# A change to a kernel

A Trainium2 kernel in raw Bass. Each change is traced through the code before it is run; then its result is given, and at the end why.

## The inputs

From the reference program:

~~~python
kernel_name = 'mk_seq_postln_d2_jaxref_r8_aa3fa8'
~~~

The reference program's inputs, by name, type and shape:

~~~text
L0_attn_x: float32 [4, 512, 128]
L0_attn_W_dkv: float32 [128, 32]
L0_attn_W_uk: float32 [32, 512]
L0_attn_W_uv: float32 [32, 512]
L0_attn_W_dq: float32 [128, 64]
L0_attn_W_uq: float32 [64, 512]
L0_attn_W_qr: float32 [64, 256]
L0_attn_W_kr: float32 [128, 32]
L0_attn_W_out: float32 [512, 128]
L0_attn_idx_wq: float32 [128, 256]
L0_attn_idx_wk: float32 [128, 64]
L0_attn_idx_w: float32 [4]
L0_attn_raw_delta: float32 [16]
L0_ffn_input_ids: int32 [2, 64]
L0_ffn_gate_w: float32 [16, 128]
L0_ffn_gate_b: float32 [16]
L0_ffn_w13: float32 [16, 128, 128]
L0_ffn_w2: float32 [16, 128, 64]
L0_ffn_w13_s: float32 [128, 128]
L0_ffn_w2_s: float32 [128, 64]
L1_attn_in_proj_w: float32 [512, 128]
L1_attn_conv_w: float32 [256, 1, 4]
L1_attn_conv_b: float32 [256]
L1_attn_x_proj_w: float32 [40, 256]
L1_attn_dt_proj_w: float32 [256, 8]
L1_attn_dt_proj_b: float32 [256]
L1_attn_A_log: float32 [256, 16]
L1_attn_D: float32 [256]
L1_attn_out_proj_w: float32 [128, 256]
L1_ffn_wg: float32 [128, 8]
L1_ffn_W: float32 [8, 128, 128]
L1_ffn_b: float32 [8, 128]
~~~

## The kernel

This version passes the check below. Parts that the changes do not touch are left out, as marked.

~~~python
from contextlib import ExitStack, contextmanager
import numpy as np
import concourse.bass as bass
from concourse import mybir
F32 = mybir.dt.float32
F16 = mybir.dt.float16
BF16 = mybir.dt.bfloat16
U32 = mybir.dt.uint32
ALU = mybir.AluOpType
ACT = mybir.ActivationFunctionType
AX = mybir.AxisListType
B, L, D = 4, 512, 128
P = 128
NT = L // P
NH, DH, DR, DC, DQ = 8, 64, 32, 32, 64
HALF = DR // 2
NIH = 4
TOPK, LW = 96, 64
NREM = TOPK - LW
NCOL = P // 4
SCALE = float(DH + DR) ** -0.5
NEG_TOP = -3.0e38
NEG = -1.0e30
NE, INTER, TOP_E = 16, 64, 4
# ... lines 25 to 31 left out
class Signal:
    def __init__(self, sem, per, unit=1, first=0):
        self.sem, self.per, self.unit, self.first, self.k = sem, per, unit, first, 0
    def up(self):
        self.k = self.k % self.per + 1
        return self.unit
    def now(self, b):
        return self.at(b, self.k)
    def at(self, b, k):
        row, ahead = b if isinstance(b, tuple) else (b, 0)
# ... lines 42 to 47 stand in the diff
    with ExitStack() as ctx:
        def sb(name, shape, dt=F32):
            return ctx.enter_context(nc.sbuf_tensor(name, shape, dt))
        def semaphore(name):
            return ctx.enter_context(nc.semaphore(name))
        def signal(name, per, unit=1, first=0):
            s = Signal(semaphore(name), per, unit, first)
            signals[name] = s
            return s
        signals = {}
        bank = [ctx.enter_context(nc.psum_tensor(f"bank{n}", [P, 512], F32)) for n in range(8)]
# ... lines 59 to 72 left out
        def w(name):
            return piece(W, at128, name)
        def wh(name):
            return piece(WH, at64, name)
        def co(name):
            return piece(CO, atc, name)
        def once(name):
# ... lines 80 to 86 stand in the diff
        WQ = sb("WQ", [64, 2, 256])
        WVO = sb("WVO", [P, 2, D])
# ... lines 89 to 98 left out
        XT = sb("XT", [P, L])
        KI = sb("KI", [P, L])
        KT = sb("KT", [P, L])
        QI = sb("QI", [P, 2, L])
        CQ = sb("CQ", [64, L])
        table = sb("table", [P, NT, 64])
        tparts = sb("tparts", [P, NT, 3, 64], BF16)
        prev_c = sb("prev_c", [64, 3, DC])
        relu_s = sb("relu_s", [P, NIH, 448])
        score = sb("score", [P, 2, 448])
# ... lines 109 to 134 stand in the diff
        PBD = sb("PBD", [P, 8, 4, 4, NH])
        RO = sb("RO", [P, 8, 34])
        RB = sb("RB", [P, NH, 34])
        PL = relu_s[:, 0:2, :].rearrange("p a (b c) -> p (a b) c", b=2)
        PLT1 = sb("PLT1", [TOPK, 4, P])
        PLT2 = sb("PLT2", [P, 4, P])
        ml = sb("ml", [P, NH])
        nml = sb("nml", [P, NH])
        ll = sb("ll", [P, NH])
        mj = sb("mj", [P, NH])
        dm = sb("dm", [P, 2, NH])
# ... lines 146 to 149 left out
        On = sb("On", [P, 2, NH, DC])
# ... lines 151 to 157 left out
        XRT = sb("XRT", [P, L])
        Y2 = sb("Y2", [P, NT, D])
        r8 = sb("r8", [P, NT, 8])
# ... lines 161 to 167 stand in the diff
        rt = HT[:, 0:6 * NT * NE].rearrange("p (k n e) -> p k n e", k=6, n=NT)
        req = SG[:, 1, 0:NT * NE * TOP_E].rearrange("p (n e k) -> p n e k", n=NT, e=NE)
        XP = sb("XP", [P, 2, L + DCONV - 1])
        SZ = sb("SZ", [P, 2, L])
# ... lines 172 to 177 stand in the diff
        dt_x, dt_a, dt_b, dt_c = (big[:, k, :, :] for k in range(4))
        ez, eu = big[:, 0, :, :], big[:, 1, :, :]
        BC = sb("BC", [P, ROWS_AHEAD, 2, L])
# ... lines 181 to 190 left out
        SG_turn = (SG, G[:, :, :].rearrange("p (k n) c -> p k (n c)", k=2))
        HT_turn = (HT[:, :], KI[:, :])
# ... lines 193 to 198 stand in the diff
        s_later = semaphore("later_weights_loaded")
        set_v = Signal(semaphore("setup_vector"), SET_VEC)
        s_seta = semaphore("setup_scalar")
        s_setp = semaphore("setup_tensor")
        hold_dve, hold_pe = semaphore("hold_vector"), semaphore("hold_tensor")
# ... lines 204 to 209 left out
        vec = signal("vector_step", PER["vec"])
        vec2 = signal("vector_step_rest", PER["vec2"])
        vec_k = signal("vector_step_keys", PER["vec_k"])
        act_s = signal("scalar_step", PER["act"])
        act_k = signal("scalar_step_keys", PER["act_k"])
        act2 = signal("scalar_step_rest", PER["act2"])
# ... lines 216 to 225 left out
        ix_ps = signal("index_scores_in_psum", 4 * NT)
        ix_relu = signal("index_relu_ready", 4 * NT)
        ix_used = signal("index_relu_used", 4 * NT)
        q_ps = signal("q_in_psum", NT)
        q_sp = signal("q_logs_ready", NT)
        q_rows = signal("q_rows_ready", NT)
# ... lines 232 to 241 stand in the diff
        gt_ok = signal("picked_keys_ready", 4 * NT)
        sr_ps = signal("picked_scores_in_psum", NT)
# ... lines 244 to 248 left out
        pbd_ps = signal("picked_probs_spread_in_psum", NT)
# ... lines 250 to 256 left out
        pl_ok = signal("local_probs_ready", 2 * NT)
        pt_ps = signal("local_probs_t_in_psum", 2 * NT)
        pt_sb = signal("local_probs_t_in_sbuf", 2 * NT)
# ... lines 260 to 359 left out
        def _(sp):
            def load(b):
                sp.dma_start(X[:, :, :], x[b].rearrange("(n p) d -> p n d", p=P)).then_inc(x_in.sem, x_in.up())
            def keys(b):
                for _ in range(KEY_PHASES):
                    yield
            def tiles(b, last=False):
                if not last:
                    sp.wait_ge(x_copied.sem, x_copied.at(b, 1))
# ... lines 369 to 375 stand in the diff
                    sp.wait_ge(psum_ok.sem, psum_ok.at(b, i + 1))
                    sp.wait_ge(ro_sb.sem, ro_sb.at(b, i + 1))
                    to = scr[i % 2].rearrange("(b x a) (h e) -> a b h x e", b=4, a=4, h=NH)
                    for a in range(4):
                        for bb in range(4):
                            p0 = 32 * a + 8 * bb
                            sp.dma_start(to[a, bb], RO[p0:p0 + 8, :, :]).then_inc(ro_st.sem, ro_st.up())
                    sp.wait_ge(ro_st.sem, ro_st.at(b, 16 * (i + 1)))
                    if i >= 1:
                        sp.wait_ge(on_ok.sem, on_ok.at(b, i))
                    sp.dma_start(RB[:, :, :].rearrange("p h e -> p (h e)"), scr[i % 2]).then_inc(rb_in.sem, rb_in.up())
# ... lines 387 to 390 left out
            def rest(b, alone=False):
                sp.wait_ge(rest_done.sem, rest_done.at(b, 0))
                for _ in range(ROUTE_PHASES - 1):
                    yield
                sp.wait_ge(ct_sb.sem, ct_sb.at(b, 1))
                sp.dma_start(comb_rows, CT[:, :]).then_inc(ct_st.sem, ct_st.up())
                sp.wait_ge(ct_st.sem, ct_st.at(b, 1))
                for e in range(2):
                    src = comb_rows.rearrange("(p e) t -> e p t", e=2)[e].unsqueeze(0).to_broadcast([64, NE // 2, L])
                    sp.dma_start(CB[64 * e:64 * e + 64, :, :], src).then_inc(cb_sb.sem, cb_sb.up())
# ... lines 401 to 403 left out
                sp.wait_ge(xd_sb.sem, xd_sb.at(b, 1))
                sp.dma_start(bc_rows, XD[DTR:DTR + 2 * DS, :]).then_inc(xd_st.sem, xd_st.up())
                sp.wait_ge(xd_st.sem, xd_st.at(b, 1))
                for n in range(DS):
# ... lines 408 to 411 left out
                    if n >= ROWS_AHEAD:
                        sp.wait_ge(dBu_ok.sem, dBu_ok.at(b, n - ROWS_AHEAD + 1))
# ... lines 414 to 437 left out
        def _(pe):
            mm = pe.matmul
# ... lines 440 to 453 left out
            def keys(b):
                pe.wait_ge(x_in.sem, x_in.at(b, 1))
                pe.sem_inc(hold_pe, 1)
# ... lines 457 to 461 left out
                if isinstance(b, tuple):
                    pe.wait_ge(ro_sb.sem, ro_sb.at(b[0], NT))
                    pe.wait_ge(g_sb.sem, g_sb.at(b[0], 4 * NT))
                    pe.wait_ge(gt_ok.sem, gt_ok.at(b[0], 4 * NT))
                mm(bank[1][:, :], w("wk2"), XT[:, :], start=True, stop=True).then_inc(proj_ps.sem, proj_ps.up())
                mm(bank[2][:, :], w("wq")[:, 0:P], XT[:, :], start=True, stop=True).then_inc(proj_ps.sem, proj_ps.up())
                mm(bank[3][:, :], w("wq")[:, P:2 * P], XT[:, :], start=True, stop=True).then_inc(proj_ps.sem, proj_ps.up())
                pe.wait_ge(proj_sb.sem, proj_sb.at(b, 1))
                mm(bank[1][0:64, :], w("dq"), XT[:, :], start=True, stop=True).then_inc(proj_ps.sem, proj_ps.up())
# ... lines 471 to 479 left out
                pe.sem_inc(hold_pe, 1)
# ... lines 481 to 483 left out
                yield
            def tiles(b):
# ... lines 486 to 508 stand in the diff
                                 QB[:, 2 * p:2 * p + 2, :, :].rearrange("p h k c -> p (h k c)"))
                    m.then_inc(qT_ps.sem, qT_ps.up())
# ... lines 511 to 533 left out
                    def local_turn(g):
                        pe.wait_ge(pl_ok.sem, pl_ok.at(b, 2 * i + g + 1))
                        if g == 1:
                            pe.wait_ge(pt_sb.sem, pt_sb.at(b, 2 * i + 1))
                        pe.sem_inc(hold_pe, 1)
# ... lines 539 to 543 left out
                    def local_out(g):
                        pe.wait_ge(pt_sb.sem, pt_sb.at(b, 2 * i + g + 1))
# ... lines 546 to 548 left out
                        pe.sem_inc(hold_pe, 1)
# ... lines 550 to 556 left out
                    def local_rows(g):
                        pe.wait_ge(lt_sb.sem, lt_sb.at(b, 2 * i + g + 1))
                        pe.sem_inc(hold_pe, 1)
# ... lines 560 to 569 left out
                    yield
                    local_out(0)
# ... lines 572 to 627 stand in the diff
                        for kind in range(3):
                            m = mm(bank[0][32 * a:32 * a + 32, 32 * xx:32 * xx + 32],
                                   QBD[:, kind, t, :, :].rearrange("p b h -> p (b h)"), GT[:, kind, t, :],
                                   start=(kind == 0), stop=(kind == 2))
# ... lines 632 to 635 left out
                    pe.sem_inc(hold_pe, 1)
                    of_bb = ident.rearrange("p (a b h) -> p b a h", a=4, b=4)
# ... lines 638 to 641 left out
                    m.then_inc(pbd_ps.sem, pbd_ps.up())
                    pe.wait_ge(pbd_ok.sem, pbd_ok.at(b, i + 1))
                    pe.sem_inc(hold_pe, 1)
# ... lines 645 to 657 left out
            def turn_rows(b, k):
# ... lines 659 to 662 left out
                pe.sem_inc(hold_pe, 1)
# ... lines 664 to 802 left out
        def _(act):
# ... lines 804 to 810 left out
            def keys(b):
                act.wait_ge(xt_ps.sem, xt_ps.at(b, 1))
                A(XT[:, :], bank[0][:, :], ACT.Copy).then_inc(xt_sb.sem, xt_sb.up())
                yield
                for k, dst in enumerate((KI[:, :], QI[:, 0, :], QI[:, 1, :], CQ[:, :])):
                    act.wait_ge(proj_ps.sem, proj_ps.at(b, k + 1))
                    src = bank[1][0:64, :] if k == 3 else bank[1 + k][:, :]
                    A(dst, src, ACT.Copy).then_inc(proj_sb.sem, proj_sb.up())
                act.wait_ge(kv_ps.sem, kv_ps.at(b, 1))
                kr = bank[0][:, 0:256].rearrange("p (n c) -> p n c", n=NT)[:, :, 32:64]
                softplus_logs(b, act_k, kr, [kr_e[:, s, :, :] for s in range(3)], kr_sp)
                yield
                act.wait_ge(kt_ps.sem, kt_ps.at(b, 1))
                A(KT[:, :], bank[1][:, :], ACT.Copy).then_inc(kt_sb.sem, kt_sb.up())
                yield
            def tiles(b):
# ... lines 827 to 837 stand in the diff
                    softplus_logs(b, act_s, bank[0][:, 0:256], [q_e[:, s, :] for s in range(3)], q_sp)
                    yield
                    act.wait_ge(qa_ok.sem, qa_ok.at(b, i + 1))
                    A(QS[:, :, 0:HALF], QA[:, :, 1, HALF:DR], ACT.Copy)
                    A(QS[:, :, HALF:DR], QA[:, :, 1, 0:HALF], ACT.Copy, scale=-1.0).then_inc(qs_ok.sem, qs_ok.up())
# ... lines 843 to 847 left out
                    A(QBT[:, :, :].rearrange("p a c -> p (a c)"), bank[2][:, :], ACT.Copy).then_inc(qT_sb.sem, qT_sb.up())
                    if i == 0:
                        act.wait_ge(qT_ps.sem, qT_ps.at(b, 2))
                        A(QAT[:, :, :].rearrange("p a c -> p (a c)"), bank[3][:, :], ACT.Copy).then_inc(qT_sb.sem, qT_sb.up())
                    yield
                    def local_probs(g):
# ... lines 854 to 861 left out
                        m.then_inc(pl_ok.sem, pl_ok.up())
                    def local_out_t(g):
# ... lines 864 to 866 left out
                        A(OLT[:, g, :], bank[4][:, 256 + P * g:256 + P * (g + 1)], ACT.Copy).then_inc(lt_sb.sem, lt_sb.up())
                    def local_keys(g):
# ... lines 869 to 874 left out
                        A(PLT2[:, :, :].rearrange("p a c -> p (a c)"), bank[1][:, :], ACT.Copy).then_inc(pt_sb.sem, pt_sb.up())
                    local_probs(0)
                    yield
                    if i >= 1:
                        act.wait_ge(oT_ps.sem, oT_ps.at(b, i))
                        A(OT[:, :, :].rearrange("p a c -> p (a c)"), bank[4][:, 256:512], ACT.Copy).then_inc(oT_sb.sem, oT_sb.up())
# ... lines 881 to 886 left out
                    def spread_query():
                        act.wait_ge(qt_ok.sem, qt_ok.at(b, i + 1))
                        if i >= 1:
                            act.wait_ge(sr_ps.sem, sr_ps.at(b, i))
# ... lines 891 to 911 stand in the diff
                        yield
                    yield
                    act.wait_ge(sr_d.sem, sr_d.at(b, i + 1))
                    A(PR[:, :, :], SRd[:, :, :], ACT.Exp, scale=SCALE).then_inc(pr_ok.sem, pr_ok.up())
                    yield
                    act.wait_ge(pbd_ps.sem, pbd_ps.at(b, i + 1))
                    for bb in range(4):
                        m = A(PBD[32 * bb:32 * bb + 32, :, :, bb, :],
                              bank[0][32 * bb:32 * bb + 32, 256:512].rearrange("p (x a h) -> p x a h", x=8, a=4), ACT.Copy)
# ... lines 921 to 926 left out
                    A(RO[:, :, 0:DC], bank[1][:, 0:256].rearrange("p (x c) -> p x c", x=8), ACT.Copy).then_inc(ro_sb.sem, ro_sb.up())
                    yield
            def merges(b):
# ... lines 930 to 933 left out
                A(OT[:, :, :].rearrange("p a c -> p (a c)"), bank[4][:, 256:512], ACT.Copy).then_inc(oT_sb.sem, oT_sb.up())
                yield
            def norm_scale(b, k):
                act.wait_ge(var_ok.sem, var_ok.at(b, k))
                A(lnv[:, :], mv[:, :, 1], ACT.Ln, bias=eps[:, :]).then_inc(act2.sem, act2.up())
                act.wait_ge(act2.sem, act2.at(b, act2.k))
# ... lines 940 to 942 left out
            def rest(b, alone=False):
                def sigmoid_logs(src, dst, done):
                    A(dst, src, ACT.Abs).then_inc(act2.sem, act2.up())
                    act.wait_ge(act2.sem, act2.now(b))
                    A(dst, dst, ACT.Exp, scale=-1.0).then_inc(act2.sem, act2.up())
                    act.wait_ge(act2.sem, act2.now(b))
# ... lines 949 to 1052 left out
        def _(pool):
# ... lines 1054 to 1087 left out
        def _(dve):
            TT, TS, STT, CP = dve.tensor_tensor, dve.tensor_scalar, dve.scalar_tensor_tensor, dve.tensor_copy
# ... lines 1090 to 1126 left out
            def merge_a(b, i):
                dve.wait_ge(rb_in.sem, rb_in.at(b, i + 1))
                TT(mj[:, :], ml[:, :], RB[:, :, 32], ALU.max).then_inc(vec.sem, vec.up())
                dve.wait_ge(vec.sem, vec.now(b))
# ... lines 1131 to 1133 left out
            def merge_b(b, i):
# ... lines 1135 to 1137 left out
                TT(den[:, 1, :], RB[:, :, 33], em[:, 1, :], ALU.mult).then_inc(vec.sem, vec.up())
                dve.wait_ge(vec.sem, vec.now(b))
                TT(den[:, 2, :], den[:, 0, :], den[:, 1, :], ALU.add).then_inc(vec.sem, vec.up())
                dve.wait_ge(vec.sem, vec.now(b))
                dve.reciprocal(den[:, 3, :], den[:, 2, :]).then_inc(vec.sem, vec.up())
                dve.wait_ge(vec.sem, vec.now(b))
                TT(fac[:, :, :], em[:, :, :], den[:, 3, :].unsqueeze(1).to_broadcast([P, 2, NH]), ALU.mult).then_inc(vec.sem, vec.up())
                dve.wait_ge(vec.sem, vec.now(b))
                TT(On[:, 0, :, :], bank[4][:, 0:256].rearrange("p (h c) -> p h c", h=NH),
                   fac[:, 0, :].unsqueeze(2).to_broadcast([P, NH, DC]), ALU.mult)
                TT(On[:, 1, :, :], RB[:, :, 0:DC], fac[:, 1, :].unsqueeze(2).to_broadcast([P, NH, DC]), ALU.mult).then_inc(vec.sem, vec.up())
                dve.wait_ge(vec.sem, vec.now(b))
                TT(On[:, 0, :, :], On[:, 0, :, :], On[:, 1, :, :], ALU.add).then_inc(on_ok.sem, on_ok.up())
                dve.wait_ge(on_ok.sem, on_ok.now(b))
            def merge_c(b, i):
                dve.wait_ge(at_ps.sem, at_ps.at(b, i + 1))
                dve.wait_ge(x_copied.sem, x_copied.at(b, 1))
                TT(Y1[:, i, :], bank[4][:, 0:P], Y1[:, i, :], ALU.add).then_inc(at_used.sem, at_used.up())
            def tiles(b):
                def rotate(dst, src, n, cos, sin, tc, tsn, done):
                    for s, tmp in ((cos, tc), (sin, tsn)):
                        m = TT(tmp.rearrange("p n (k c) -> p n k c", k=2), src.rearrange("p n (k c) -> p n k c", k=2),
                               s.unsqueeze(1).unsqueeze(1).to_broadcast([P, n, 2, HALF]), ALU.mult)
                    m.then_inc(vec.sem, vec.up())
                    dve.wait_ge(vec.sem, vec.now(b))
# ... lines 1163 to 1185 stand in the diff
                    CP(QA[:, :, 0, :], bank[0][:, 256:512].rearrange("p (h c) -> p h c", h=NH))
                    CP(QB[:, :, 0, :], bank[0][:, 256:512].rearrange("p (h c) -> p h c", h=NH))
# ... lines 1188 to 1204 stand in the diff
                            m = dve.tensor_reduce(ml[:, 4 * g + k:4 * g + k + 3:2],
                                                  bank[2 + k][:, :].rearrange("p (h c) -> p h c", h=2)[:, :, c0:224],
                                                  AX.X, ALU.max)
                        m.then_inc(vec.sem, vec.up())
                        dve.wait_ge(vec.sem, vec.now(b))
# ... lines 1210 to 1228 stand in the diff
                    yield
                    yield
                    if i >= 1:
                        dve.wait_ge(qbd_ok.sem, qbd_ok.at(b, i))
                    dve.wait_ge(qs_ok.sem, qs_ok.at(b, i + 1))
# ... lines 1234 to 1246 stand in the diff
                            dve.wait_ge(ro_ps.sem, ro_ps.at(b, i))
                        picked = bank[2 + c % 2][:, :].rearrange("p (k t j) -> p k t j", k=2, t=8)
                        TT(GT[:, 1:3, 8 * c:8 * c + 8, :], picked[:, 1:2, :, :].to_broadcast([P, 2, 8, 32]),
# ... lines 1250 to 1261 stand in the diff
                    if i == 0:
                        TT(SR[:, :, :], sp_, co("rmask"), ALU.add).then_inc(vec.sem, vec.up())
                        dve.wait_ge(vec.sem, vec.now(b))
                        sp_ = SR[:, :, :]
                    else:
                        dve.wait_ge(ro_st.sem, ro_st.at(b, 16 * i))
# ... lines 1268 to 1277 stand in the diff
                yield
                merge_b(b, NT - 1)
                yield
            def norm_sums(b, Y):
                dve.sem_inc(hold_dve, 1)
# ... lines 1283 to 1286 left out
                dve.sem_inc(hold_dve, 1)
# ... lines 1288 to 1297 left out
            def close(b):
                dve.wait_ge(at_ps.sem, at_ps.at(b, NT))
                dve.wait_ge(x_copied.sem, x_copied.at(b, 1))
                TT(Y1[:, NT - 1, :], bank[4][:, 0:P], Y1[:, NT - 1, :], ALU.add).then_inc(at_used.sem, at_used.up())
# ... lines 1302 to 1305 left out
            def rest(b, alone=False):
# ... lines 1307 to 1309 left out
                TS(rt[:, 1, :, :], rt[:, 0, :, :], 1.0, None, ALU.add).then_inc(vec2.sem, vec2.up())
# ... lines 1311 to 1313 left out
                TT(rt[:, 3, :, :], rt[:, 2, :, :], w("gb").unsqueeze(1).to_broadcast([P, NT, NE]), ALU.add).then_inc(vec2.sem, vec2.up())
# ... lines 1315 to 1505 left out
                dve.tensor_reduce(csum[:, :], mk[:, :, :].rearrange("p n e -> p e n"), AX.X, ALU.add).then_inc(vec2.sem, vec2.up())
                dve.wait_ge(vec2.sem, vec2.now(b))
                TT(cum[:, :], cum[:, :], csum[:, :], ALU.add).then_inc(vec2.sem, vec2.up())
                dve.wait_ge(vec2.sem, vec2.now(b))
                CP(cum_bf[:, :], cum[:, :]).then_inc(vec2.sem, vec2.up())
# ... lines 1511 to 1513 left out
                TT(Y2[:, :, :], bank[7][:, :].rearrange("p (n d) -> p n d", n=NT), XR[:, :, :], ALU.add).then_inc(vec2.sem, vec2.up())
                dve.wait_ge(vec2.sem, vec2.now(b))
                for i in range(NT):
                    for k in range(2):
                        dve.wait_ge(e_ps.sem, e_ps.at(b, 2 * i + k + 1))
                        for e in range(4):
                            done = e_used if e == 3 else vec2
                            STT(out=Y2[:, i, :], in0=bank[5 + k][:, e * P:(e + 1) * P], scalar=gate[:, i, 4 * k + e:4 * k + e + 1],
                                in1=Y2[:, i, :], op0=ALU.mult, op1=ALU.add).then_inc(done.sem, done.up())
# ... lines 1523 to 1533 left out
            dve.memset(eps[:, :], EPS)
            dve.memset(ones_bf[:, :], 1.0)
# ... lines 1536 to 1542 stand in the diff
            CP(WQ[:, 0, :], wh("qr"))
            dve.wait_ge(s_seta, 2)
            TS(Aneg[:, :, :], Aneg[:, :, :], -1.0, None, ALU.mult).then_inc(set_v.sem, set_v.up())
            dve.wait_ge(set_v.sem, set_v.k)
            TS(dl[:, 1, :], dl[:, 0, :], 1.0, None, ALU.add).then_inc(set_v.sem, set_v.up())
# ... lines 1548 to 1550 left out
            TS(dl[:, 3, :], dl[:, 2, :], -2.0 * np.pi, np.pi, ALU.mult, ALU.add).then_inc(set_v.sem, set_v.up())
            dve.wait_ge(set_v.sem, set_v.k)
            TS(dl[:, 3, :], dl[:, 3, :], 3.1415925, -3.1415925, ALU.min, ALU.max).then_inc(set_v.sem, set_v.up())
# ... lines 1554 to 1562 left out
            TS(dl[:, 7, :], dl[:, 4, :], -1.0, None, ALU.mult).then_inc(set_v.sem, set_v.up())
# ... lines 1564 to 1573 left out
            TT(trig[:, 1, :, :], trig[:, 1, :, :], trig_t[:, 1, :, :], ALU.add).then_inc(set_v.sem, set_v.up())
            dve.wait_ge(set_v.sem, set_v.k)
            rank_trig = SR[:, 0:2, :].rearrange("p s (k c) -> p s k c", k=2)
            for k in range(2):
                m = CP(rank_trig[:, :, k, :], trig[:, :, 8, :])
            m.then_inc(set_v.sem, set_v.up())
            dve.wait_ge(set_v.sem, set_v.k)
            dve.transpose(rank_turn[:, :, :], SR[:, 0:2, :]).then_inc(set_v.sem, set_v.up())
            dve.wait_ge(set_v.sem, set_v.k)
            assert set_v.k == SET_VEC
            dve.sem_inc(attn_done.sem, 1)
            dve.sem_inc(rest_done.sem, 1)
# ... lines 1586 to 1592 stand in the diff
ROUTE_PHASES, EXPERT_PHASES, NORM_PHASES, SCAN_IN_PHASES, SCAN_OUT_PHASES, TOP1_PHASES = 2, 19, 1, 9, 1, 10
def pack(pieces, rows):
# ... lines 1595 to 1604 left out
def constants():
# ... lines 1606 to 1608 left out
    pos = np.zeros((P, 9), np.float32)
# ... lines 1610 to 1620 left out
    a, bb, xx, j = (np.arange(P) // 32)[:, None, None], (np.arange(P) // 8 % 4)[:, None, None], \
# ... lines 1622 to 1671 left out
~~~

## The check

Each version is built for the chip and then run in the instruction-level simulator with its race detector on. The run must end, and the outputs must be finite and agree with the reference within bounds. A version can fail by a data race, a semaphore race, a deadlock, NaN or inf, wrong values, a read of memory that it has not written, or a refusal by the build. The simulator fills memory that was never written with NaN and refuses most reads of bytes that still belong to an earlier tile.

## Change 1, to the kernel above

~~~diff
--- before.py
+++ after.py
@@ -42,6 +42,8 @@
         return row * (self.per * self.unit) + (self.first + k + ahead * self.per) * self.unit
 def index_width(i):
     return P * i + P - LW
+def round_of(i, c, kt):
+    return 2 * i * (i + 1) + c * (i + 1) + kt
 def first_width(i):
     return TOPK if i == 0 else LW
 def build(nc, x, w128, w64, consts, setup_c, out, at128, at64, atc, ats):
@@ -80,7 +82,6 @@
             return piece(CS, ats, name)
         ident = co("ident")
         ident_bf = sb("ident_bf", [P, P], BF16)
-        ident_h = sb("ident_h", [P, P], F16)
         tri_bf = sb("tri_bf", [P, P], BF16)
         ones_bf = sb("ones_bf", [P, P], BF16)
         lmask_bf = sb("lmask_bf", [P, 2, 224], BF16)
@@ -109,26 +110,24 @@
         tres = score[:, :, :].rearrange("p a c -> p (a c)")[:, 0:512].rearrange("p (s n c) -> p s n c", s=2, n=NT)
         top = sb("top", [P, NREM])
         idx = sb("idx", [P, NREM], U32)
-        idxT = sb("idxT", [P, NCOL], U32)
-        idxh = sb("idxh", [P, NCOL], F16)
+        idxh = sb("idxh", [P, NREM], F16)
         q_e = sb("q_e", [P, 3, 256])
         kr_e = q_e[:, :, 0:NT * DR].rearrange("p s (n c) -> p s n c", n=NT)
         SR = sb("SR", [P, 8, 32])
         SRd = sb("SRd", [P, 8, 32])
         PR = sb("PR", [P, 8, 32])
-        PT = sb("PT", [P, 8, 32])
-        muq, qr_c, qr_s = SR, SRd, PT
+        muq, qr_c, qr_s = SR, SRd, PR
         krot = PR[:, :, :].rearrange("p (s n) c -> p s n c", s=2)
         QA = sb("QA", [P, NH, 2, 32])
-        QS = sb("QS", [P, NH, 32])
+        QS = q_e[:, 0, :].rearrange("p (h c) -> p h c", h=NH)
         QB = sb("QB", [P, NH, 2, 32])
         KD = QB[:, :, :, :].rearrange("p (n a) k c -> p n a (k c)", n=NT)
-        QBT = sb("QBT", [P, 4, P])
+        QBT = XT[:, :].rearrange("p (a c) -> p a c", a=4)
         QT = sb("QT", [P, 3, NCOL, NH])
         QBD = sb("QBD", [P, 3, NCOL, 4, NH])
-        ib = sb("ib", [P, 2, 4 * P], F16)
-        onehot = sb("onehot", [P, 2, NT, 4 * P], BF16)
-        QAT = onehot[:, 1, :, :].rearrange("p n c -> p (n c)").bitcast(F32)[:, 0:4 * P].rearrange("p (a c) -> p a c", a=4)
+        ib = sb("ib", [P, 4, 8 * P], F16)
+        onehot = sb("onehot", [P, 4, 8 * P], BF16)
+        QAT = onehot[:, 3, :].bitcast(F32).rearrange("p (a c) -> p a c", a=4)
         G = sb("G", [P, NCOL, DC])
         GT = sb("GT", [P, 3, NCOL, 32])
         rank_turn = sb("rank_turn", [P, 2, 32])
@@ -161,7 +160,6 @@
         ri = sb("ri", [P, NT, 8], U32)
         rif = sb("rif", [P, NT, 8])
         rs = sb("rs", [P, 2, NT])
-        CT = sb("CT", [NE, L])
         CB = big[:, :, :, :].rearrange("p k j t -> p (k j) t")
         SG = sb("SG", [P, 2, L])
         HT = sb("HT", [P, L])
@@ -172,6 +170,7 @@
         CV = sb("CV", [P, 2, L])
         U = sb("U", [P, 2, L])
         XD = sb("XD", [DTR + 2 * DS, L])
+        CT = XD[0:NE, :]
         DEL = sb("DEL", [P, 2, L])
         DU = sb("DU", [P, 2, L])
         dA, dBu = big[:, 0:2, :, :], big[:, 2:4, :, :]
@@ -193,6 +192,7 @@
         GTs = CT[0:NE2, :]
         OUT = CV[:, :, :].rearrange("p j t -> p (j t)")[:, 0:NT * D].rearrange("p (n d) -> p n d", n=NT)
         scr = nc.dram_tensor("rows_bounce", [2, P, NH * 34], F32, kind="Internal").ap()
+        idx_rows = nc.dram_tensor("idx_rows", [2, P * NREM], F16, kind="Internal").ap()
         comb_rows = nc.dram_tensor("comb_rows", [NE, L], F32, kind="Internal").ap()
         bc_rows = nc.dram_tensor("bc_rows", [2 * DS, L], F32, kind="Internal").ap()
         s_load = semaphore("weights_loaded")
@@ -232,10 +232,10 @@
         qT_ps = signal("qt_in_psum", NT + 1)
         qT_sb = signal("qt_in_sbuf", NT + 1)
         idx_ok = signal("idx_columns_ready", NT)
-        ib_ps = signal("idx_spread_in_psum", 8 * NT)
-        ib_sb = signal("idx_spread_in_sbuf", 8 * NT)
-        oh_ok = signal("onehot_round_ready", 8 * NT)
-        g_round = signal("rows_round_in_psum", 8 * NT)
+        idx_st = signal("idx_rows_stored", NT, 16)
+        ib_in = [signal(f"idx_spread_ready_chunk_{c}", NT, 16) for c in range(4)]
+        oh_ok = signal("onehot_round_ready", round_of(NT, 0, 0))
+        oh_used = signal("onehot_round_picked", round_of(NT, 0, 0))
         g_sb = signal("picked_latents_ready", 4 * NT)
         qa_ok = signal("query_turned_by_place", NT)
         qs_ok = signal("query_swapped", NT)
@@ -369,7 +369,16 @@
                     sp.sem_inc(hold_sp, 1)
                     load(b + 1)
                 for i in range(NT):
-                    for _ in range(TILE_PHASES - 1):
+                    for _ in range(3):
+                        yield
+                    sp.wait_ge(idx_ok.sem, idx_ok.at(b, i + 1))
+                    sp.dma_start(idx_rows[i % 2].rearrange("(q j) -> q j", j=NREM), idxh[:, :]).then_inc(idx_st.sem, idx_st.up())
+                    sp.wait_ge(idx_st.sem, idx_st.at(b, i + 1))
+                    of_chunk = idx_rows[i % 2].rearrange("(b c x) -> c b x", b=4, c=4)
+                    for c in range(4):
+                        sp.dma_start(ib[:, c, :].rearrange("p (b x) -> p b x", b=4),
+                                     of_chunk[c].unsqueeze(0).to_broadcast([P, 4, 2 * P])).then_inc(ib_in[c].sem, ib_in[c].up())
+                    for _ in range(TILE_PHASES - 4):
                         yield
                     if i == 0:
                         sp.wait_ge(attn_done.sem, attn_done.at(b, 0))
@@ -486,23 +495,26 @@
                 for i in range(NT):
                     Wi, W0 = index_width(i), first_width(i)
                     c0 = 96 - W0
+                    def index_scores(t, h, k):
+                        o, Wt = 64 * (h % 2), index_width(t)
+                        mm(bank[k][:, 0:Wt], QI[o:o + 64, h // 2, t * P:(t + 1) * P], KI[o:o + 64, 0:Wt],
+                           start=True, stop=True).then_inc(ix_ps.sem, ix_ps.up())
                     if i == 0:
                         pe.wait_ge(kt_sb.sem, kt_sb.at(b, 1))
+                        for h in range(NIH):
+                            index_scores(0, h, h)
+                        pe.wait_ge(ix_relu.sem, ix_relu.at(b, 1))
                     else:
                         pe.wait_ge(ro_sb.sem, ro_sb.at(b, i))
                         pe.wait_ge(g_sb.sem, g_sb.at(b, 4 * i))
                         pe.wait_ge(gt_ok.sem, gt_ok.at(b, 4 * i))
-                    for h in range(NIH):
-                        o = 64 * (h % 2)
-                        mm(bank[h][:, 0:Wi], QI[o:o + 64, h // 2, i * P:(i + 1) * P], KI[o:o + 64, 0:Wi],
-                                      start=True, stop=True).then_inc(ix_ps.sem, ix_ps.up())
-                    pe.wait_ge(ix_relu.sem, ix_relu.at(b, 4 * i + 1))
                     mm(bank[0][:, :], CQ[:, i * P:(i + 1) * P], WQ[:, :, :].rearrange("p a c -> p (a c)"),
                                  start=True, stop=True).then_inc(q_ps.sem, q_ps.up())
                     yield
                     yield
                     pe.wait_ge(q_rows.sem, q_rows.at(b, i + 1))
-                    pe.wait_ge(ix_relu.sem, ix_relu.at(b, 4 * i + 4))
+                    if i == 0:
+                        pe.wait_ge(ix_relu.sem, ix_relu.at(b, 4))
                     pe.sem_inc(hold_pe, 1)
                     for p in range(4):
                         m = turn(bank[2][:, p * P:(p + 1) * P],
@@ -572,56 +584,44 @@
                     local_turn(1)
                     local_rows(0)
                     yield
-                    def spread(r):
-                        if r < 2:
-                            pe.wait_ge(pt_sb.sem, pt_sb.at(b, 2 * i + 2))
-                            pe.wait_ge(idx_ok.sem, idx_ok.at(b, i + 1))
+                    def pick(c):
+                        if c >= 2:
+                            pe.wait_ge(g_sb.sem, g_sb.at(b, 4 * i + c - 1))
+                            pe.wait_ge(gt_ok.sem, gt_ok.at(b, 4 * i + c - 1))
                         else:
-                            pe.wait_ge(ib_sb.sem, ib_sb.at(b, 8 * i + r - 1))
-                        for q in range(4):
-                            t = 4 * r + q
-                            m = mm(bank[r % 2][:, q * P:(q + 1) * P], idxh[:, t:t + 1].to_broadcast([P, P]),
-                                   ident_h[:, :], start=True, stop=True)
-                        m.then_inc(ib_ps.sem, ib_ps.up())
-                    def pick(r):
-                        c = r // 2
-                        pe.wait_ge(oh_ok.sem, oh_ok.at(b, 8 * i + r + 1))
-                        if r % 2 == 0:
-                            if c >= 2:
-                                pe.wait_ge(g_sb.sem, g_sb.at(b, 4 * i + c - 1))
-                                pe.wait_ge(gt_ok.sem, gt_ok.at(b, 4 * i + c - 1))
-                            else:
-                                pe.wait_ge(pl_ok.sem, pl_ok.at(b, 2 * i + 2))
-                        chosen = onehot[:, r % 2, :, :].rearrange("p n (q bb j) -> p n bb q j", q=4, bb=4)
-                        for kind in range(2):
-                            at = 256 * kind + P * (r % 2)
-                            for kt in range(i + 1):
+                            pe.wait_ge(pl_ok.sem, pl_ok.at(b, 2 * i + 2))
+                        for kt in range(i + 1):
+                            n = round_of(i, c, kt)
+                            pe.wait_ge(oh_ok.sem, oh_ok.at(b, n + 1))
+                            for kind in range(2):
                                 for part in range(3):
                                     for bb in range(4):
-                                        m = mm(bank[2 + c % 2][32 * bb:32 * bb + 32, at:at + P],
-                                               tparts[:, kt, part, 32 * kind:32 * kind + 32], chosen[:, kt, bb, :, :],
-                                               start=(r % 2 == 0 and kind == 0 and kt == 0 and part == 0),
+                                        m = mm(bank[2 + c % 2][32 * bb:32 * bb + 32, 256 * kind:256 * kind + 256],
+                                               tparts[:, kt, part, 32 * kind:32 * kind + 32],
+                                               onehot[:, n % 4, 256 * bb:256 * bb + 256],
+                                               start=(kind == 0 and kt == 0 and part == 0),
                                                stop=(kt == i and part == 2), skip_group_check=True)
-                        m.then_inc(g_round.sem, g_round.up())
-                    spread(0)
+                            m.then_inc(oh_used.sem, oh_used.up())
                     local_out(1)
-                    spread(1)
+                    if i < NT - 1:
+                        for h in range(2):
+                            index_scores(i + 1, h, h)
                     local_rows(1)
                     yield
                     if i == 0:
                         pe.wait_ge(parts_ok.sem, parts_ok.at(b, 1))
                     for c in range(4):
-                        pick(2 * c)
-                        if c < 3:
-                            spread(2 * c + 2)
-                        pick(2 * c + 1)
-                        if c < 3:
-                            spread(2 * c + 3)
+                        pick(c)
+                        if c == 0 and i < NT - 1:
+                            for h in range(2, 4):
+                                pe.wait_ge(ix_relu.sem, ix_relu.at(b, 4 * i + 3 + h))
+                                index_scores(i + 1, h, h - 2)
                         yield
                     pe.wait_ge(gt_ok.sem, gt_ok.at(b, 4 * i + 4))
                     pe.wait_ge(g_sb.sem, g_sb.at(b, 4 * i + 4))
                     pe.wait_ge(qbd_ok.sem, qbd_ok.at(b, i + 1))
-                    pe.wait_ge(ib_sb.sem, ib_sb.at(b, 8 * i + 8))
+                    if i < NT - 1:
+                        pe.wait_ge(ix_relu.sem, ix_relu.at(b, 4 * i + 8))
                     pe.sem_inc(hold_pe, 1)
                     for t in range(NCOL):
                         xx, a = t // 4, t % 4
@@ -827,11 +827,15 @@
                 for i in range(NT):
                     Wi, W0 = index_width(i), first_width(i)
                     c0 = 96 - W0
-                    for h in range(NIH):
-                        act.wait_ge(ix_ps.sem, ix_ps.at(b, 4 * i + h + 1))
-                        if i >= 1:
-                            act.wait_ge(ix_used.sem, ix_used.at(b, 4 * i + h - 3))
-                        A(relu_s[:, h, 0:Wi], bank[h][:, 0:Wi], ACT.Relu).then_inc(ix_relu.sem, ix_relu.up())
+                    def index_relu(t, h, k):
+                        Wt = index_width(t)
+                        act.wait_ge(ix_ps.sem, ix_ps.at(b, 4 * t + h + 1))
+                        if t >= 1:
+                            act.wait_ge(ix_used.sem, ix_used.at(b, 4 * t + h - 3))
+                        A(relu_s[:, h, 0:Wt], bank[k][:, 0:Wt], ACT.Relu).then_inc(ix_relu.sem, ix_relu.up())
+                    if i == 0:
+                        for h in range(NIH):
+                            index_relu(0, h, h)
                     act.wait_ge(q_ps.sem, q_ps.at(b, i + 1))
                     if i >= 1:
                         act.wait_ge(q_rows.sem, q_rows.at(b, i))
@@ -891,21 +895,17 @@
                         for bb in range(4):
                             m = A(QBD[32 * bb:32 * bb + 32, :, :, bb, :], QT[32 * bb:32 * bb + 32, :, :, :], ACT.Copy)
                         m.then_inc(qbd_ok.sem, qbd_ok.up())
-                    def spread(r):
-                        act.wait_ge(ib_ps.sem, ib_ps.at(b, 8 * i + r + 1))
-                        if r >= 2:
-                            act.wait_ge(oh_ok.sem, oh_ok.at(b, 8 * i + r - 1))
-                        A(ib[:, r % 2, :], bank[r % 2][:, :], ACT.Copy).then_inc(ib_sb.sem, ib_sb.up())
-                    spread(0)
-                    spread(1)
                     local_out_t(1)
                     spread_query()
+                    if i < NT - 1:
+                        for h in range(2):
+                            index_relu(i + 1, h, h)
                     yield
                     for c in range(4):
-                        if c < 3:
-                            spread(2 * c + 2)
-                            spread(2 * c + 3)
-                        act.wait_ge(g_round.sem, g_round.at(b, 8 * i + 2 * c + 2))
+                        if c == 1 and i < NT - 1:
+                            for h in range(2, 4):
+                                index_relu(i + 1, h, h - 2)
+                        act.wait_ge(oh_used.sem, oh_used.at(b, round_of(i, c + 1, 0)))
                         if i >= 1 and c == 0:
                             act.wait_ge(sr_ps.sem, sr_ps.at(b, i))
                         A(GT[:, 0, 8 * c:8 * c + 8, :].rearrange("p t j -> p (t j)"), bank[2 + c % 2][:, 0:256], ACT.Copy).then_inc(g_sb.sem, g_sb.up())
@@ -1163,23 +1163,44 @@
                     TT(dst[:, :, 0:HALF], tc[:, :, 0:HALF], tsn[:, :, HALF:DR], ALU.subtract)
                     TT(dst[:, :, HALF:DR], tc[:, :, HALF:DR], tsn[:, :, 0:HALF], ALU.add).then_inc(done.sem, done.up())
                     dve.wait_ge(done.sem, done.now(b))
-                for i in range(NT):
-                    Wi, W0 = index_width(i), first_width(i)
-                    c0 = 96 - W0
-                    dve.wait_ge(ix_relu.sem, ix_relu.at(b, 4 * i + 1))
-                    TS(score[:, 0, 0:Wi], relu_s[:, 0, 0:Wi], w("idxw")[:, 0:1], None, ALU.mult).then_inc(ix_used.sem, ix_used.up())
+                def index_sum(t):
+                    Wt = index_width(t)
+                    dve.wait_ge(ix_relu.sem, ix_relu.at(b, 4 * t + 1))
+                    TS(score[:, 0, 0:Wt], relu_s[:, 0, 0:Wt], w("idxw")[:, 0:1], None, ALU.mult).then_inc(ix_used.sem, ix_used.up())
                     dve.wait_ge(ix_used.sem, ix_used.now(b))
                     for h in range(1, NIH):
-                        dve.wait_ge(ix_relu.sem, ix_relu.at(b, 4 * i + h + 1))
-                        STT(out=score[:, 0, 0:Wi], in0=relu_s[:, h, 0:Wi], scalar=w("idxw")[:, h:h + 1],
-                                 in1=score[:, 0, 0:Wi], op0=ALU.mult, op1=ALU.add).then_inc(ix_used.sem, ix_used.up())
+                        dve.wait_ge(ix_relu.sem, ix_relu.at(b, 4 * t + h + 1))
+                        STT(out=score[:, 0, 0:Wt], in0=relu_s[:, h, 0:Wt], scalar=w("idxw")[:, h:h + 1],
+                                 in1=score[:, 0, 0:Wt], op0=ALU.mult, op1=ALU.add).then_inc(ix_used.sem, ix_used.up())
                         dve.wait_ge(ix_used.sem, ix_used.now(b))
-                    lo = 0 if i == 0 else Wi - P
-                    mask = co("top0") if i == 0 else co("top1")
-                    TT(score[:, 0, lo:Wi], score[:, 0, lo:Wi], mask, ALU.add).then_inc(vec.sem, vec.up())
+                    lo = 0 if t == 0 else Wt - P
+                    mask = co("top0") if t == 0 else co("top1")
+                    TT(score[:, 0, lo:Wt], score[:, 0, lo:Wt], mask, ALU.add).then_inc(vec.sem, vec.up())
                     dve.wait_ge(vec.sem, vec.now(b))
+                def top8(t, r):
+                    Wt = index_width(t)
+                    cur, nxt = score[:, r % 2, 0:Wt], score[:, (r + 1) % 2, 0:Wt]
+                    dve.sem_inc(hold_dve, 1)
+                    dve.max(top[:, 8 * r:8 * r + 8], cur).then_inc(vec.sem, vec.up())
+                    dve.wait_ge(vec.sem, vec.now(b))
+                    dve.sem_inc(hold_dve, 1)
+                    m = dve.max_index(idx[:, 8 * r:8 * r + 8], top[:, 8 * r:8 * r + 8], cur)
+                    if r < 3:
+                        m = dve.match_replace(nxt, top[:, 8 * r:8 * r + 8], cur, NEG_TOP)
+                    m.then_inc(vec.sem, vec.up())
+                    dve.wait_ge(vec.sem, vec.now(b))
+                for i in range(NT):
+                    W0 = first_width(i)
+                    c0 = 96 - W0
+                    if i == 0:
+                        index_sum(0)
+                        top8(0, 0)
+                        top8(0, 1)
+                    top8(i, 2)
                     yield
                     dve.wait_ge(q_sp.sem, q_sp.at(b, i + 1))
+                    if i >= 1:
+                        dve.wait_ge(pbd_ps.sem, pbd_ps.at(b, i))
                     STT(out=muq[:, :, :].rearrange("p h c -> p (h c)"), in0=bank[0][:, 0:256], scalar=0.0,
                              in1=q_e[:, 2, :], op0=ALU.max, op1=ALU.add).then_inc(vec.sem, vec.up())
                     dve.wait_ge(vec.sem, vec.now(b))
@@ -1188,17 +1209,6 @@
                     rotate(QA[:, :, 1, :], muq[:, :, :], NH, trig[:, 0, i, :], trig[:, 1, i, :], qr_c[:, :, :], qr_s[:, :, :], qa_ok)
                     rotate(QB[:, :, 1, :], muq[:, :, :], NH, trig[:, 0, 4 + i, :], trig[:, 1, 4 + i, :], qr_c[:, :, :], qr_s[:, :, :], q_rows)
                     yield
-                    def top8(r):
-                        cur, nxt = score[:, r % 2, 0:Wi], score[:, (r + 1) % 2, 0:Wi]
-                        dve.sem_inc(hold_dve, 1)
-                        dve.max(top[:, 8 * r:8 * r + 8], cur).then_inc(vec.sem, vec.up())
-                        dve.wait_ge(vec.sem, vec.now(b))
-                        dve.sem_inc(hold_dve, 1)
-                        m = dve.max_index(idx[:, 8 * r:8 * r + 8], top[:, 8 * r:8 * r + 8], cur)
-                        if r < 3:
-                            m = dve.match_replace(nxt, top[:, 8 * r:8 * r + 8], cur, NEG_TOP)
-                        m.then_inc(vec.sem, vec.up())
-                        dve.wait_ge(vec.sem, vec.now(b))
                     def local_max(g):
                         dve.wait_ge(sl_ps.sem, sl_ps.at(b, 2 * i + g + 1))
                         for k in range(2):
@@ -1210,19 +1220,13 @@
                         TS(nml[:, 4 * g:4 * g + 4], ml[:, 4 * g:4 * g + 4], -SCALE, None, ALU.mult).then_inc(ml_ok.sem, ml_ok.up())
                     if i >= 1:
                         merge_a(b, i - 1)
-                    top8(0)
+                    top8(i, 3)
+                    CP(idxh[:, :], idx[:, :]).then_inc(idx_ok.sem, idx_ok.up())
                     if i >= 1:
                         merge_b(b, i - 1)
                     yield
                     local_max(0)
-                    top8(1)
-                    top8(2)
-                    yield
-                    top8(3)
-                    dve.transpose(idxT[:, :], idx[:, :]).then_inc(vec.sem, vec.up())
-                    dve.wait_ge(vec.sem, vec.now(b))
-                    CP(idxh[:, :], idxT[:, :]).then_inc(idx_ok.sem, idx_ok.up())
-                    dve.wait_ge(idx_ok.sem, idx_ok.now(b))
+                    yield
                     local_max(1)
                     if i >= 1:
                         merge_c(b, i - 1)
@@ -1234,13 +1238,13 @@
                     dve.transpose(QT[:, 0:2, :, :].rearrange("p k t h -> p h k t"), QA[:, :, :, :])
                     dve.transpose(QT[:, 2, :, :].rearrange("p t h -> p h t"), QS[:, :, :]).then_inc(qt_ok.sem, qt_ok.up())
                     yield
-                    def onehots(r):
-                        dve.wait_ge(ib_sb.sem, ib_sb.at(b, 8 * i + r + 1))
-                        if 8 * i + r >= 2:
-                            dve.wait_ge(g_round.sem, g_round.at(b, 8 * i + r - 1))
+                    def onehots(c):
+                        dve.wait_ge(ib_in[c].sem, ib_in[c].at(b, i + 1))
                         for kt in range(i + 1):
-                            m = TS(onehot[:, r % 2, kt, :], ib[:, r % 2, :], co("pos")[:, kt:kt + 1], None, ALU.is_equal)
-                        m.then_inc(oh_ok.sem, oh_ok.up())
+                            n = round_of(i, c, kt)
+                            if n >= 4:
+                                dve.wait_ge(oh_used.sem, oh_used.at(b, n - 3))
+                            TS(onehot[:, n % 4, :], ib[:, c, :], co("pos")[:, kt:kt + 1], None, ALU.is_equal).then_inc(oh_ok.sem, oh_ok.up())
                     def turned(c):
                         dve.wait_ge(g_sb.sem, g_sb.at(b, 4 * i + c + 1))
                         if c == 0 and i >= 1:
@@ -1250,12 +1254,13 @@
                            rank_turn[:, :, :].unsqueeze(2).to_broadcast([P, 2, 8, 32]), ALU.mult)
                         dve.transpose(G[:, 8 * c:8 * c + 8, :], picked[:, 0, :, :]).then_inc(gt_ok.sem, gt_ok.up())
                     for c in range(4):
-                        onehots(2 * c)
-                        onehots(2 * c + 1)
+                        onehots(c)
                         if c >= 1:
                             turned(c - 1)
                         yield
                     turned(3)
+                    if i < NT - 1:
+                        index_sum(i + 1)
                     yield
                     dve.wait_ge(sr_ps.sem, sr_ps.at(b, i + 1))
                     sp_ = bank[0][:, 0:256].rearrange("p (x j) -> p x j", x=8)
@@ -1268,10 +1273,14 @@
                     dve.tensor_reduce(RO[:, :, 32], sp_, AX.X, ALU.max).then_inc(vec.sem, vec.up())
                     dve.wait_ge(vec.sem, vec.now(b))
                     TT(SRd[:, :, :], sp_, RO[:, :, 32:33].to_broadcast([P, 8, 32]), ALU.subtract).then_inc(sr_d.sem, sr_d.up())
+                    if i < NT - 1:
+                        top8(i + 1, 0)
                     dve.wait_ge(sr_d.sem, sr_d.now(b))
                     yield
                     dve.wait_ge(pr_ok.sem, pr_ok.at(b, i + 1))
                     dve.tensor_reduce(RO[:, :, 33], PR[:, :, :], AX.X, ALU.add).then_inc(psum_ok.sem, psum_ok.up())
+                    if i < NT - 1:
+                        top8(i + 1, 1)
                     yield
             def merges(b):
                 merge_a(b, NT - 1)
@@ -1536,7 +1545,6 @@
             dve.memset(cum_bf[:, :], 0.0)
             dve.wait_ge(s_load, 64)
             CP(ident_bf[:, :], ident)
-            CP(ident_h[:, :], ident)
             CP(tri_bf[:, :], once("tri"))
             CP(lmask_bf[:, :, :], once("lmask"))
             TS(dtb2[:, :], w("dtb"), 2.0, None, ALU.mult)
@@ -1586,7 +1594,7 @@
             rows_loop(keys, tiles, merges, close, rest, dve.Fori)
         for name, s in signals.items():
             assert s.k == s.per, f"{name} rises {s.k} times in a batch row, not {s.per}"
-PER = {"vec": 89, "vec2": 70, "vec_k": 6, "act": 8, "act2": 33, "act_k": 2}
+PER = {"vec": 85, "vec2": 70, "vec_k": 6, "act": 8, "act2": 33, "act_k": 2}
 SET_SIN = 5
 SET_VEC = 11
 KEY_PHASES, TILE_PHASES, MERGE_PHASES = 3, 14, 2
~~~

### Trace

1. The diff, in order:
- `round_of` is added.
- `ident_h`, `idxT`, `PT`, and the separate `QS`, `QBT` and `CT` are dropped. `qr_s` becomes `PR`, `QS` becomes `q_e[:, 0]`, `QBT` becomes `XT`, `CT` becomes `XD[0:NE]`.
- `ib` becomes [P,4,1024] F16, `onehot` [P,4,1024] BF16, and `QAT` is slot 3 of `onehot`.
- DRAM `idx_rows` is added. Signals `idx_st`, `ib_in[0..3]`, `oh_used` replace `ib_ps`, `ib_sb`, `g_round`.
- SP: idxh goes to DRAM and is broadcast into `ib`.
- PE: index scores of tile i+1 move into tile i on banks 0 and 1; `pick` goes by chunk.
- ACT: `index_relu` moves likewise; `spread` goes.
- DVE: `index_sum` and `top8` move early; `onehots` goes by chunk; a `pbd_ps` wait is added. PER vec is 85.

2. Counts. `round_of(i,c,kt)` starts tiles at 0, 4, 12, 24 and gives `round_of(4,0,0)` = 40. The rounds are 4(i+1) per tile: 4+8+12+16 = 40, for both `oh_ok` and `oh_used`. `idx_st` and each `ib_in[c]` rise four times with unit 16. The vec signal loses only the `idxT` transpose, four rises: 89 - 4 = 85. `index_sum` and the four `top8` rounds still run once per tile (0 and 1 of tile 0 at its start, of i+1 inside tile i, rounds 2 and 3 in the tile itself). `ix_ps`, `ix_relu` and `ix_used` stay at 16.

3. Phases. SP has 3 yields, then TILE_PHASES-4 = 10, so 13 as before. DVE yields: 1 after `top8(i,2)`, 1 after rotate, 1 after `merge_b`, 1 after `local_max(0)`, 2 after `local_max(1)`, 1 after the transposes, 4 chunks, 1, 1, 1 = 14. SP waits `idx_ok` in its fourth phase, while DVE raises it in its third. `merge_a` before it needs `rb_in` of tile i-1, which SP issued in the previous tile. No cycle there.

4. Do the indices land in the same columns? `idx_rows` holds q*32+j. `"(b c x) -> c b x"` has x = 256, so the element is b*1024 + c*256 + x, which is query 32b+8c+x//32 and rank x%32. The old route block-transposed idx, so spread column 32bb+j of t held query 32bb+t, rank j. The output `[32bb.., 256*kind + ...]` is (t 8, j 32), which is what `picked` expects. The layouts agree. F16 holds integers below 448 exactly.

5. DMA ordering. The store reads `idxh` after `idx_ok`. The loads follow `sp.wait_ge(idx_st...)`, the full 16 per DMA, as the Trainium skill's DMA page asks for a DMA reading what another wrote. Each chunk has its own semaphore and one DMA in flight on it. There is no cast and the destination partitions are dim 0. Is `idxh` rewritten while still read? DVE passed `ib_in` of tile i, issued after `idx_st`, before the next CP. Is `ib` overwritten under DVE? The next load follows the next `idx_ok`, and DVE before that passed `g_sb`, which ACT raised after `oh_used`, hence after `oh_ok`. Closed for `idx_rows` too.

6. `onehot` slots. Round n waits `oh_used.at(b, n - 3)`, the end of round n-4. For i=3, c=0: n=24 waits 21 and n=27 waits 24, all of tile 2. c=1 (28..31) waits 25..28, which `pick(0)` supplies. c=2 (32..35) waits 29..32 from `pick(1)`, gated by `pl_ok` and by `oh_ok` of its own rounds. c=3 (36..39) waits 33..36 from `pick(2)`, which needs `g_sb` and `gt_ok` at 4i+1: `turned(0)`, issued after `onehots(1)`. `pick(3)` needs 4i+2, `turned(1)`, issued after `onehots(2)`. No cycle. Rounds 0 to 3 of a new row have no wait, but `turned(3)` of the last tile waited `g_sb` 16, after `oh_used` 40.

7. `QAT` in slot 3: 1024 BF16 is 2048 bytes, 512 F32, so it fits. Round 3 of tile 0 overwrites it. PE reads it for the tile-0 local scores, and DVE's `local_max(1)` waited `sl_ps` 2 before any `onehots`. ACT's write in the next row follows `qT_ps`, after PE's last picks in order.

8. Accumulation. `start` is true on kind 0, kt 0, part 0, once per quadrant bb. By the Trainium skill's PSUM page that clears the bank's bits on that quadrant, so kind 1, kt 0 overwrites its 256 columns and later parts add. Each quadrant gets one start per chunk. The reordered kinds do no harm. N=256 with 512 columns in all is one bank.

9. Banks 0 and 1. Scores h=0,1 of i+1 follow `local_out(1)`, which waits `pt_sb` 2i+2, the evacuation of the transposed probabilities. h=2 waits `ix_relu` 4i+5 (head 0) and h=3 waits 4i+6, matching banks 0 and 1. The picked scores wait 4i+8 before bank 0. Tile i+1's q matmul waits `ro_sb` i+1, behind the score and probability reads. At i=3 no index scores exist, and `pt_sb` covers the bank. Banks 2 and 3 at i>=1 are guarded by `g_sb` and `gt_ok` 4i.

10. `relu_s` also holds `PL`. Does relu(i+1,0) overwrite PL under PE's transposes? ACT issues it after `local_out_t(1)`, whose PE producer comes after `local_turn(1)`, and after ACT's second `pt_sb` copy of those transposes. The other direction: `local_probs(0)` of i+1 needs the local maximum, after `index_sum(i+1)` on DVE. Closed. ACT/PE handoff: PE `pick(0)`, then h=2 needs relu h=0, which needs `ix_ps` 4i+5, `local_out_t(1)`, `spread_query` and the earlier `ix_used` 4i+1. ACT's c=1 relu needs PE's c=0 issue. No cycle.

11. `qr_s = PR`. PE's read for the probability spread ends at `pbd_ps`, and `dve.wait_ge(pbd_ps.sem, pbd_ps.at(b, i))` precedes the rotation. DVE's own sum read is earlier, with waits between. At i=0 PE's `keys` and its `ro_sb` NT wait stand between rows. ACT rewrites PR only after `sr_d`.

12. `QS` in `q_e[:, 0]`. It is written after `qa_ok`, when the softplus is finished. DVE reads only `q_e[:, 2]` for muq. Its transpose of QS raises `qt_ok`, which ACT's `spread_query` awaits before the next tile's softplus. Closed.

13. `QBT` in `XT`. ACT writes after `qT_ps`, behind PE's key projections in order, and the next XT write follows `xt_ps`, behind PE's last QBT reads. Any later XT reader lies in left-out lines; none is printed.

14. `CT` in `XD`. CT goes out by DMA, and `cb_sb` is issued after `ct_st`; XD is filled in the later scan phases. XD is stored with `xd_st` before the BC rows. The XD and `GTs` writers are left out, so this is not settled in print. `CT` is `XD[0:NE]`, so the two share rows, and nothing printed shows them in use at once.

15. `score`, `top` and `idx` now carry tile i+1's state across the tile border. Between `index_sum(i+1)` and `top8(i+1,3)` nothing printed but the `top8` rounds between them touches `score`; `tres` belongs outside the tiles. idx[0:8] is overwritten after the `idxh` copy on the same engine, with many waits between.

16. Space: +6144 for `ib`; -256 `ident_h`, -128 `idxT`, -1024 `PT`, -1024 `QS`, -2048 `QBT`, -2048 `CT`. Net -384 bytes. `idxh` and `onehot` keep their size.

17. No fault was found. The riskiest new access is relu(i+1,0) on `PL`'s bytes, closed by the `local_out_t(1)` order; next is slot 3 of `onehot`, closed by `sl_ps`. The residual risk lies in the unseen XT and XD users. The forecast is a pass.

Verdict before the run: it passes the check (chance of passing: 83 in 100).

### Result

The version passed the check. It also gave the right result on a Trainium2 chip.

## Why change 1 passed

A near version failed with a semaphore race:

~~~text
SemaphoreRace: DVE (I-12176) waits for semaphore $140 idx_spread_ready >= 16, which can be met by SP (I-65) (incremented it to 16) and also by SP (I-68) (incremented it to 64): on hardware the wait may pass after either.
~~~

From that version to this one:

~~~diff
--- before.py
+++ after.py
@@ -234,5 +234,5 @@
         idx_ok = signal("idx_columns_ready", NT)
         idx_st = signal("idx_rows_stored", NT, 16)
-        ib_in = signal("idx_spread_ready", 4 * NT, 16)
+        ib_in = [signal(f"idx_spread_ready_chunk_{c}", NT, 16) for c in range(4)]
         oh_ok = signal("onehot_round_ready", round_of(NT, 0, 0))
         oh_used = signal("onehot_round_picked", round_of(NT, 0, 0))
@@ -378,5 +378,5 @@
                     for c in range(4):
                         sp.dma_start(ib[:, c, :].rearrange("p (b x) -> p b x", b=4),
-                                     of_chunk[c].unsqueeze(0).to_broadcast([P, 4, 2 * P])).then_inc(ib_in.sem, ib_in.up())
+                                     of_chunk[c].unsqueeze(0).to_broadcast([P, 4, 2 * P])).then_inc(ib_in[c].sem, ib_in[c].up())
                     for _ in range(TILE_PHASES - 4):
                         yield
@@ -1240,5 +1240,5 @@
                     yield
                     def onehots(c):
-                        dve.wait_ge(ib_in.sem, ib_in.at(b, 4 * i + c + 1))
+                        dve.wait_ge(ib_in[c].sem, ib_in[c].at(b, i + 1))
                         for kt in range(i + 1):
                             n = round_of(i, c, kt)
~~~

The easiest place to break is the index spread. SP issues four loads into `ib[:, c, :]` back to back, and DVE uses the chunks one at a time. In the near version all four raised one semaphore. The message says the wait for `idx_spread_ready >= 16` can be met by SP (I-65), which took it to 16, and by SP (I-68), which took it to 64. These are likely the first and last of the four chunk loads.

The Trainium skill's DMA page gives the rule. A DMA raises its semaphore in parts, as up to 16 SDMA engines finish, so two DMAs in flight on one semaphore can fill each other's count. A count of 16 then does not show that chunk 0 has landed.

Here `ib_in` is a list, each load does `.then_inc(ib_in[c].sem, ib_in[c].up())`, and DVE waits `ib_in[c].at(b, i + 1)`. Each semaphore has one load in flight. The next tile's load waits for `idx_ok`, which DVE raises only after it has waited for all four chunks of this tile.

The DRAM bounce is ordered too: `sp.wait_ge(idx_st.sem, idx_st.at(b, i + 1))` stands between store and loads. Reuse of `onehot[:, n % 4, :]` is held by `oh_used.at(b, n - 3)`.

The trace in hindsight. The forecast was right. Step 5 decided it: it gave each chunk its own semaphore with one DMA in flight, which is the point on which the near version failed. Steps 6 and 10 closed the slot reuse and the `PL` overlap. The recounts hold: 40 rounds, 85 for `vec`, 14 DVE phases and a net -384 bytes in the sum of step 16. Steps 13 and 14 left the later readers of `XT` and the writers of `XD` and `GTs` to left-out lines, and step 15 placed `tres` outside the tiles without its users printed. The simulator pass settles these for the race detector and for values; the chip run adds right results.

To carry over. When one producer issues several DMAs back to back and the consumer waits for each in turn, check that every load in flight has its own semaphore and that the next load on it is issued only after the previous one was waited for.
